# A change to a kernel

A Trainium2 kernel in raw Bass for eight cores. Each change is traced through the code before it is run; then its result is given, and at the end why.

## The inputs

From the reference program:

~~~python
kernel_name = 'mk_sandwich_d1_jaxref_2048_308333'
def setup_inputs(seed: int = 0):
    np.random.seed(seed)
    _w = jnp.asarray
    def _L0_attn_setup():
        import jax, jax.numpy as jnp
        import numpy as np
        B, S, DM = (2, 2048, 2048)
        H, KVH, HD = (16, 4, 128)
        REP = H // KVH
        ROPE_BASE = 10000.0
        EPS = 1e-06
        def _rope_tables(seq_len, dim):
            inv_freq = 1.0 / ROPE_BASE ** (jnp.arange(0, dim, 2, dtype=jnp.float32) / dim)
            t = jnp.arange(seq_len, dtype=jnp.float32)
            freqs = jnp.outer(t, inv_freq)
            emb = jnp.concatenate([freqs, freqs], -1)
            return (jnp.cos(emb), jnp.sin(emb))
        def _rotate_half(x):
            d = x.shape[-1] // 2
            return jnp.concatenate([-x[..., d:], x[..., :d]], axis=-1)
        key = jax.random.key(seed)
        k0, k1, k2, k3, k4 = jax.random.split(key, 5)
        w = lambda k, o, i: jax.random.normal(k, (o, i), jnp.float32) * (1.0 / np.sqrt(i))
        return {'x': jax.random.normal(k0, (B, S, DM), jnp.float32), 'Wq': w(k1, H * HD, DM), 'Wk': w(k2, KVH * HD, DM), 'Wv': w(k3, KVH * HD, DM), 'Wo': w(k4, DM, H * HD)}
    _L0_attn_in = _L0_attn_setup()
    def _L0_ffn_setup():
        import jax, jax.numpy as jnp
        import numpy as np
        EPS = 1e-08
        def _quantize(w):
            gamma = jnp.mean(jnp.abs(w))
            return jnp.clip(jnp.round(w / (gamma + EPS)), -1.0, 1.0)
        def _bitlinear(x, w):
            return jnp.matmul(x, _quantize(w).T)
        key = jax.random.key(seed)
        k1, k2, k3, k4 = jax.random.split(key, 4)
        d, h = (2048, 5632)
        x = jax.random.normal(k1, (4, 2048, d), dtype=jnp.float32)
        w1 = jax.random.normal(k2, (h, d), dtype=jnp.float32)
        w2 = jax.random.normal(k3, (h, d), dtype=jnp.float32)
        w3 = jax.random.normal(k4, (d, h), dtype=jnp.float32)
        return {'x': x, 'w1': w1, 'w2': w2, 'w3': w3}
    _L0_ffn_in = _L0_ffn_setup()
    _d = {
        "L0_attn_x": _L0_attn_in["x"],
        "L0_attn_Wq": _L0_attn_in["Wq"],
        "L0_attn_Wk": _L0_attn_in["Wk"],
        "L0_attn_Wv": _L0_attn_in["Wv"],
        "L0_attn_Wo": _L0_attn_in["Wo"],
        "L0_ffn_w1": _L0_ffn_in["w1"],
        "L0_ffn_w2": _L0_ffn_in["w2"],
        "L0_ffn_w3": _L0_ffn_in["w3"],
    }
    _x0 = _d["L0_attn_x"]
    _d["L0_attn_x"] = jax.random.normal(jax.random.fold_in(jax.random.key(seed), 1), (8, 2048, 2048), dtype=_x0.dtype)
    del _x0
    return _d
~~~

## The kernel

This version passes the check below. Parts that the changes do not touch are left out, as marked.

~~~python
import numpy as np
import ml_dtypes
from contextlib import ExitStack
import concourse.bass as bass
import concourse.mybir as mybir
from concourse.bass_utils import run_bass_kernel_spmd
from concourse.alu_op_type import AluOpType as OP
F32 = mybir.dt.float32
BF16 = mybir.dt.bfloat16
FP8 = mybir.dt.float8e4
AF = mybir.ActivationFunctionType
AXL = mybir.AxisListType
BF = ml_dtypes.bfloat16
S, D, HD = 2048, 2048, 128
NT = 16
HFF = 5632
NHC = HFF // 128
NW = HFF * D
EPS_LN, EPS_ATT, EPS_Q = 1e-5, 1e-6, 1e-8
NU = 80
LAG = 22
NPAIR = 44
ARENA_F32 = 52984
Q0 = 0
XN = 65536
KF = 131072
VT = 147456
RING = 163840
WB = 180224
CS = 188416
TMP = 196608
FIX = 208896
W3Q = 65536
TX = 65536
GATE = 114688
PU = KF + 6144
WS1 = KF
QS1 = VT
HIDO = VT + 8192
QS0 = 188416
WS0 = 196608
EARLY = 196608
W3T = 202752
SB = 204800
# ... lines 45 to 47 left out
OD = 40960
class Pieces:
    def __init__(self):
        self.rows = []
# ... lines 52 to 55 left out
        gam = iter(range(176))
        def put(place, eng, kind, idx):
            n = len(self.rows)
            self.rows.append((eng, kind, idx))
            self.at.setdefault(place, []).append(n)
            tot[eng] += 1
            self.cnt.append(dict(tot))
            if kind != "gam":
                self.cast[(kind, idx)] = tot[eng]
        def gamma(place, engs):
            for e in engs:
                k = next(gam, None)
                if k is not None:
                    put(place, e, "gam", k)
# ... lines 70 to 103 left out
        self.slot, self.use, self.prev = [], [], []
# ... lines 105 to 111 left out
    def of(self, place, eng):
        return [n for n in self.at.get(place, []) if self.rows[n][0] == eng]
PC = Pieces()
NPC = len(PC.rows)
NRA, NRD = PC.cnt[-1]["A"], PC.cnt[-1]["D"]
def q_unit(r):
    if r < 16:
        return r % 4, r // 4
    return 4 + 4 * ((r - 16) // 16) + r % 4, (r // 4) % 4
def upd_count(j):
    return 15 * (j // 16) + min(j % 16 + 1, 15)
PLAIN = [(0, 0), (0, 1), (0, 2), (1, 0), (1, 1), (1, 2), (0, 3), (1, 3)]
ORDER = [(1, 0), (6, 0), (5, 0), (1, 1), (6, 1), (5, 1), (7, 0), (2, 0), (4, 0), (7, 1), (3, 0),
         (2, 1), (4, 1), (3, 1)]
OUTS = [(1, 2), (0, 0), (1, 0), (1, 3), (0, 2), (0, 1), (1, 1), (0, 3)]
BANKS = {1: 0, 2: 0, 6: 1, 7: 1, 5: 2, 3: 2, 4: 3}
NCU = 8 + 14 * (NPAIR - 1)
def strip_of(p):
    return (p // 2) % 2, 2 * (p // 4) + p % 2
def done_u(m, prod, j):
    return 8 + 14 * (m - 1) + ORDER.index((prod, j)) + 1
def end_u(m):
    return 8 + 14 * m
def nth(m, j):
    return 2 * (m - 1) + j + 1
def hid_n(m, k, tb):
    return 8 * ((m - 1) // 2) + OUTS.index((k, tb)) + 1
def sig_n(m, k, tb):
    return 8 * (m // 2 - 1) + OUTS.index((k, tb)) + 1
G3_AT, Q3_AT = {}, {}
_k = 0
for _m in range(1, 19):
    G3_AT[_m] = list(range(_k, min(_k + (2 if _m % 2 else 3), NHC)))
    _k += len(G3_AT[_m])
P_G3 = 19
for _m in range(20, 42):
    Q3_AT[_m] = [2 * (_m - 20), 2 * (_m - 20) + 1]
G3_NTH, _c = {}, {0: 0, 1: 0}
for _m in G3_AT:
    for _k in G3_AT[_m]:
        _c[_m % 2] += 1
        G3_NTH[_k] = (_m % 2, _c[_m % 2])
class Strips:
    def __init__(self):
        self.rows = [("q", p) for p in range(4)]
        for m in range(1, NPAIR):
# ... lines 158 to 161 left out
        self.slot, self.use, self.prev = [], [], []
# ... lines 163 to 171 left out
        self.signs, c = {}, 0
        for row in self.rows:
# ... lines 174 to 176 left out
SC = Strips()
def build_nc():
    nc = bass.Bass("TRN2", target_bir_lowering=False)
    def ext(name, shape, dt=F32):
        return nc.dram_tensor(name, shape, dt, kind="ExternalInput").ap()
# ... lines 182 to 191 left out
    y = nc.dram_tensor("y", [S, D], F32, kind="ExternalOutput").ap()
    x1s = nc.dram_tensor("x1s", [S, D], F32, kind="Internal").ap()
    w3f = nc.dram_tensor("w3f", [NHC, 128, 2048], FP8, kind="Internal").ap()
    hids = nc.dram_tensor("hids", [8, 128, NHC, 256], BF16, kind="Internal").ap()
    with ExitStack() as ctx:
        big = ctx.enter_context(nc.sbuf_tensor("arena", [128, ARENA_F32], F32))
        psa = ctx.enter_context(nc.psum_tensor("psa", [128, 2048], F32))
        psb = ctx.enter_context(nc.psum_tensor("psb", [128, 2048], F32))
        arena = big[:]
        def sem(name):
            return ctx.enter_context(nc.semaphore(name))
        def f32(off, cols):
            return arena[:, off // 4:off // 4 + cols]
        def b16(off, cols):
            return arena[:, off // 4:off // 4 + cols // 2].bitcast(BF16)
        def f8(off, cols):
            return arena[:, off // 4:off // 4 + cols // 4].bitcast(FP8)
        def bank(k, c0=0, n=512):
            t = psa if k < 4 else psb
            return t[:, 512 * (k % 4) + c0:512 * (k % 4) + c0 + n]
        def bank16(k):
            return bank(k).bitcast(BF16)
        def after(eng, s, n):
            if n > 0:
                eng.wait_ge(s, n)
# ... lines 217 to 242 left out
        mv2, lnv2, rstd2 = col[:, 8:10], col[:, 10:11], col[:, 11:12]
        nmr = col[:, 12:13]
        eps_ln, eps_ln4, eps_at = col[:, 13:14], col[:, 14:15], col[:, 15:16]
        gsum = col[:, 16:19]
        thr = col[:, 20:26]
# ... lines 248 to 250 left out
        cring = [f32(RING + 8192 * n, 2048) for n in range(3)] + [f32(EARLY, 2048)]
        qop = [[b16(q + 4096 * k, 2048) for k in range(2)] for q in (QS0, QS1)]
        wsum = [[b16(w + 2048 * k, 1024) for k in range(3)] for w in (WS0, WS1)]
        sb = b16(SB, 2048)
        w3t = f8(W3T, 2048)
# ... lines 256 to 267 left out
        def strip(g, h):
            if g == 3:
                return b16([WB, WB + 4096, KF, KF + 4096][h], 2048)
            return b16(49152 + 4096 * h, 2048)
        def unit_strip(r):
            return strip(None if r < 16 else (r - 16) // 16, r % 4)
        def qchunk(g, i):
            return q_all[:, 4 * g:4 * g + 4, 128 * i:128 * i + 128]
        def hv(ap):
            return ap.rearrange("p (h t) -> p h t", t=128)
# ... lines 278 to 294 left out
        b_r1, b_nm, b_xb, b_x1 = sem("b_r1"), sem("b_nm"), sem("b_xb"), sem("b_x1")
        b_bn2, b_st2, b_ln2, b_r2 = sem("b_bn2"), sem("b_st2"), sem("b_ln2"), sem("b_r2")
# ... lines 297 to 299 left out
        c_sgn, c_q = sem("c_sgn"), sem("c_q")
        c_g3 = [sem("c_g3_dve"), sem("c_g3_act")]
        c_u, c_sig0, c_sig, c_hid = sem("c_u"), sem("c_sig0"), sem("c_sig"), sem("c_hid")
# ... lines 303 to 306 left out
        w_st = sem("w3_st")
# ... lines 308 to 310 left out
        h_first = sem("hid_first")
# ... lines 312 to 315 left out
        BR = [0, 1, 2, 7, 3, 4]
        PB = [1, 2, 0]
        def parts(t):
            return 4 if t == NT - 1 else 1
        ND = [sum(parts(t) for t in range(k)) for k in range(NT + 1)]
        block = ctx.enter_context(nc.Block())
        @block.sync
        def _(sp):
            def load_piece(n):
# ... lines 325 to 342 left out
                else:
                    sp.wait_ge(r_dve, PC.cnt[p]["D"])
                sp.dma_start(out=ring[sl], in_=src).then_inc(r_ld[sl], 16)
            def load_pieces(place):
                for n in PC.at.get(place, []):
                    load_piece(n)
# ... lines 349 to 359 left out
            def load_strip(n):
# ... lines 361 to 370 left out
                        sp.wait_ge(r_dve, NRD)
                    elif SC.slot[n] == 2:
                        sp.wait_ge(b_tr, 32)
                    else:
                        sp.wait_ge(b_u, 8)
                        sp.wait_ge(b_cp, 8)
                elif SC.rows[p][0] == "g":
                    who, c = G3_NTH[SC.rows[p][1]]
                    sp.wait_ge(c_g3[who], c)
                elif SC.rows[p][0] == "w":
                    sp.wait_ge(c_q, SC.signs[SC.rows[p]])
                else:
                    sp.wait_ge(c_sgn, SC.signs[SC.rows[p]])
                sl = SC.slot[n]
                sp.dma_start(out=cring[sl], in_=src).then_inc(s_ld[sl], 16)
            for i in range(NT):
                if i == 9:
                    load_strip(0)
                if i == 13:
                    load_strip(1)
                load_pieces(("b", i))
            for n in range(2, len(SC.rows)):
                load_strip(n)
            def load_x1(t):
                if t < 2:
                    sp.wait_ge(c_u, NCU)
                    sp.wait_ge(x1_st[t], 128)
                else:
                    sp.wait_ge(d_y, ND[t - 1])
                sp.dma_start(out=x1d[t % 2], in_=x1s[128 * t:128 * t + 128, :]).then_inc(x1_ld[t % 2], 16)
            sp.wait_ge(h_st[0], 16 * 20)
            sp.wait_ge(h_st[1], 16 * 20)
            sp.wait_ge(c_sgn, 2 * NHC + NHC)
            sp.wait_ge(c_g3[0], 44 - 18)
            sp.wait_ge(c_g3[1], 18)
            sp.dma_start(out=hbuf[0][:, 0:40], in_=hids[0, :, 0:40]).then_inc(h_first, 16)
            def load_w3(n, lo, hi):
                sp.dma_start(out=w3q[:, lo:hi], in_=w3f[lo:hi].rearrange("h p o -> p h o")).then_inc(w_ld[n], 16)
            sp.wait_ge(w_st, 16 * NHC)
            sp.wait_ge(c_u, done_u(NPAIR - 1, 5, 1))
            load_w3(0, 0, 8)
            load_w3(1, 8, 16)
            sp.wait_ge(c_u, done_u(NPAIR - 1, 4, 1))
            load_w3(2, 16, 24)
            sp.wait_ge(c_u, NCU)
            sp.wait_ge(c_hid, 4 * NHC)
            for n in range(3, 6):
                load_w3(n, 8 * n, min(8 * n + 8, NHC))
# ... lines 419 to 433 left out
        def _(pool):
# ... lines 435 to 442 left out
            for i in range(NT):
                pool.wait_ge(b_x1, i + 1)
                pool.dma_start(out=x1s[128 * i:128 * i + 128, :], in_=ob[i % 2]).then_inc(x1_st[i % 2], 16)
                if i + 2 < NT:
                    pool.dma_start(out=xr[i % 2], in_=x0[128 * (i + 2):128 * (i + 3), :]).then_inc(
                        xr_ld[i % 2], 16)
            def store_hid(m, k):
                hc = 2 * (m // 2) + k
                pool.wait_ge(c_hid, max(hid_n(m, k, tb) for tb in range(4)))
                pool.dma_start(out=hids[:, :, hc, :].rearrange("a p t -> p a t"),
                               in_=hout[k].rearrange("p (a t) -> p a t", t=256)).then_inc(h_st[k], 16)
            def store_w3(k):
                pool.wait_ge(c_q, SC.signs[("w", k)])
                pool.dma_start(out=w3f[k], in_=w3t).then_inc(w_st, 16)
            for m in range(1, NPAIR + 1):
                if m >= 2 and (m - 1) % 2 == 1:
                    store_hid(m - 1, 1)
                    store_hid(m - 1, 0)
                for k in Q3_AT.get(m - 1, [])[1:]:
                    store_w3(k)
                for k in Q3_AT.get(m, [])[:1]:
                    store_w3(k)
            for t in range(NT):
                n = D // parts(t)
                for k in range(parts(t)):
                    pool.wait_ge(d_y, ND[t] + k + 1)
                    pool.dma_start(out=y[128 * t:128 * t + 128, n * k:n * k + n],
                                   in_=od[t % 2][:, n * k:n * k + n]).then_inc(y_st[t % 2], 16)
        @block.tensor
        def _(pe):
            def transposes(src, banks, s, first_wait):
                for half in range(2):
                    first_wait(half)
                    for k in range(8):
                        d = 8 * half + k
                        mm = pe.transpose(bank16(banks[half])[:, 128 * k:128 * k + 128],
                                          src[:, 128 * d:128 * d + 128], ident)
                    mm.then_inc(s, 1)
            def t1(i):
                pe.wait_ge(a_xn, i + 1)
                if i == 0:
                    pe.wait_ge(c_ld, 16)
                def banks_free(half):
                    after(pe, a_xnt, 2 * (i - 2) + half + 1)
                transposes(xnb[i % 2], (4, 5) if i % 2 == 0 else (6, 7), a_tr, banks_free)
            def v_unit(i):
                pe.wait_ge(a_xnt, 2 * i + 2)
                if i == 0:
                    pe.wait_ge(r_act, PC.cast[("wv", 7)])
                after(pe, a_v, i - 1)
                for d in range(16):
                    mm = pe.matmul(bank((i + 1) % 2), xn_all[:, i // 4, d, 128 * (i % 4):128 * (i % 4) + 128],
                                   wvb[:, 512 * d:512 * d + 512], start=(d == 0), stop=(d == 15))
                mm.then_inc(a_pv, 1)
# ... lines 497 to 503 left out
            def unit_mms(r, d0, d1):
                w = unit_strip(r)
                tb = q_unit(r)[1]
                for d in range(d0, d1):
                    mm = pe.matmul(bank(PB[r % 3]), w[:, 128 * d:128 * d + 128], xn_all[:, tb, d],
                                   start=(d == 0), stop=False, skip_group_check=True)
                return mm
            def rot(r):
                pe.wait_ge(a_cs, r + 1)
                pe.matmul(bank(PB[r % 3]), perm, qs, start=False, stop=True,
                          skip_group_check=True).then_inc(a_rot, 1)
            def scores(j):
                g, i = j // 16, j % 16
                pe.wait_ge(a_fin, 16 + 16 * g + 4 * (i // 4) + 4)
                after(pe, t_m, j)
                pe.matmul(bank(3), kf_all[:, g, 128 * i:128 * i + 128], qchunk(g, i),
                          start=True, stop=True).then_inc(t_s, 1)
            def state(j):
                g, i = j // 16, j % 16
                if i == 15:
                    return
                pe.wait_ge(t_ke, j // 4 + 1)
                if j > 0:
                    pe.wait_ge(t_st, upd_count(j - 1))
                kt = ktok[(j // 4) % 2][:, 128 * (i % 4):128 * (i % 4) + 128]
                pe.matmul(bank(6, 0, 128), kt, v_all[:, i, 128 * g:128 * g + 128],
                          start=(i == 0), stop=False, skip_group_check=True)
                pe.matmul(bank(6, 128, 128), kt, ones,
                          start=False, stop=False, skip_group_check=True).then_inc(t_sc, 1)
            def num_den(j):
                g, i = j // 16, j % 16
# ... lines 535 to 548 left out
            def k_tokens(b):
                after(pe, t_ke, b)
                pe.wait_ge(a_fin, 16)
                for k in range(4):
                    i = 4 * (b % 4) + k
                    mm = pe.transpose(bank16(7)[:, 128 * k:128 * k + 128],
                                      kf_all[:, b // 4, 128 * i:128 * i + 128], ident)
                mm.then_inc(t_kt, 1)
# ... lines 557 to 582 left out
            def wo_mm(i, oc, b, u):
                return pe.matmul(bank(BR[u % 6]), q_all[:, oc, 128 * i:128 * i + 128],
                                 wo_t[:, oc, 512 * b:512 * b + 512], start=(oc == 0), stop=(oc == 15))
# ... lines 586 to 611 left out
            def t2(i, banks):
                pe.wait_ge(b_xn, i + 1)
                def banks_free(half):
                    after(pe, b_xnt, 2 * (i - 1) + half + 1)
                transposes(xn2[i % 2], banks, b_tr, banks_free)
# ... lines 617 to 637 left out
            def sum_mm(bk, w):
                pe.wait_ge(g_sum, w + 1)
                pe.matmul(bank(bk, 0, 1), onesf, gsum[:, w:w + 1], start=True, stop=True).then_inc(g_mm, 1)
# ... lines 641 to 661 left out
            def weights(m, prod):
                qa, qb = qop[m % 2]
                s1, s2, s4 = wsum[m % 2]
                return {1: qa[:, 0:1024], 2: qa[:, 1024:2048], 3: s4, 4: qb[:, 1024:2048], 5: s1, 6: s2,
                        7: qb[:, 0:1024]}[prod]
            def tokens(prod, j, d):
                if prod in (4, 5, 6):
                    return tx[{5: 1, 6: 2, 4: 4}[prod]][:, d, 512 * j:512 * j + 512]
                c = 512 * j + (1024 if prod in (3, 7) else 0)
                return q_all[:, d + (8 if prod in (2, 3) else 0), c:c + 512]
# ... lines 672 to 709 left out
            def ffn2_mm(t, b, hc):
                return pe.matmul(bank(4 * (t % 2) + b), hbuf[(t // 2) % 2][:, hc, 128 * (t % 2):128 * (t % 2) + 128],
                                 w3q[:, hc, 512 * b:512 * b + 512], start=(hc == 0), stop=(hc == NHC - 1))
            for t in range(NT):
# ... lines 714 to 730 left out
                if t == 1:
                    pe.wait_ge(c_hid, 4 * NHC)
                for b in range(4):
                    after(pe, d_cp, 4 * (t - 2) + b + 1)
# ... lines 735 to 738 left out
        def _(act):
            def use_pieces(place, lo=0, hi=9):
                for n in PC.of(place, "A")[lo:hi]:
                    _, kind, k = PC.rows[n]
                    act.wait_ge(r_ld[PC.slot[n]], 16 * PC.use[n])
                    src = ring[PC.slot[n]]
                    if kind == "gam":
                        act.activation(src, src, AF.Abs, accum_out=gcol[:, k:k + 1]).then_inc(r_act, 1)
                        continue
                    if kind == "wv":
                        dst = wvb[:, 1024 * k:1024 * k + 1024]
                    elif kind == "wk":
                        dst = strip(None, k // 2)[:, 1024 * (k % 2):1024 * (k % 2) + 1024]
                    elif kind == "wq":
                        g, h = k // 8, (k // 2) % 4
                        if g < 3:
                            act.wait_ge(a_p, 13 + 16 * g + h)
                        elif h < 2:
                            act.wait_ge(a_tr, 32)
                        else:
                            act.wait_ge(t_s, 32)
                        dst = strip(g, h)[:, 1024 * (k % 2):1024 * (k % 2) + 1024]
                    else:
                        act.wait_ge(a_p, 68 + 4 * (k // 8))
                        dst = wo_t[:, k // 2, 1024 * (k % 2):1024 * (k % 2) + 1024]
                    act.copy(dst, src).then_inc(r_act, 1)
            def rstd1(i):
                act.wait_ge(a_stat, i + 1)
                act.activation(lnv[i % 2], mv[i % 2][:, 1:2], AF.Ln, bias=eps_ln).then_inc(a_ln, 1)
                act.wait_ge(a_ln, i + 1)
                act.activation(rstd[i % 2], lnv[i % 2], AF.Exp, scale=-0.5).then_inc(a_rstd, 1)
            def evict1(i):
                for half in range(2):
                    act.wait_ge(a_tr, 2 * i + half + 1)
                    act.copy(xn_all[:, i // 4, 8 * half:8 * half + 8, 128 * (i % 4):128 * (i % 4) + 128],
                             hv(bank16((4 if i % 2 == 0 else 6) + half))).then_inc(a_xnt, 1)
            def copy_v(i):
                act.wait_ge(a_pv, i + 1)
                act.copy(v_all[:, i], bank((i + 1) % 2)).then_inc(a_v, 1)
# ... lines 778 to 791 left out
            def copy_qb(r):
                act.wait_ge(a_p, r + 1)
                after(act, a_cs, r - 1)
                act.copy(qb[r % 2], bank(PB[r % 3])).then_inc(a_qb, 1)
            def exp_r(r):
                act.wait_ge(a_rot, r + 1)
                after(act, a_fin, r)
                act.activation(ex, bank(PB[r % 3]), AF.Exp).then_inc(a_exp, 1)
            def recip(j):
                act.wait_ge(t_nd, j + 1)
                after(act, t_o, j)
                act.activation(rc, bank(5), AF.Ln, bias=eps_at).then_inc(t_ln, 1)
                act.wait_ge(t_ln, j + 1)
                act.activation(rc, rc, AF.Exp, scale=-1.0).then_inc(t_x, 1)
            for r in range(NU + 7):
                if 1 <= r <= NU:
# ... lines 808 to 813 left out
            def copy_o(i, b):
                u = 4 * i + b
                act.wait_ge(b_u, u + 1)
                if b == 0:
                    if i < 2:
                        act.wait_ge(t_s, 64)
                    else:
                        act.wait_ge(x1_st[i % 2], 16 * (i // 2))
                        act.wait_ge(b_xn, i - 1)
                act.copy(ob[i % 2][:, 512 * b:512 * b + 512], bank(BR[u % 6])).then_inc(b_cp, 1)
            def rstd_o(i):
                act.wait_ge(b_st1, i + 1)
                act.activation(lnv[0], mv[0][:, 1:2], AF.Ln, bias=eps_ln).then_inc(b_ln1, 1)
                act.wait_ge(b_ln1, i + 1)
                act.activation(rstd[0], lnv[0], AF.Exp, scale=-0.5).then_inc(b_r1, 1)
            def x_bias(i):
                act.wait_ge(b_nm, i + 1)
                act.wait_ge(xr_ld[i % 2], 16 * (i // 2 + 1))
                act.activation(xr[i % 2], xr[i % 2], AF.Identity, bias=nmr).then_inc(b_xb, 1)
            def rstd_x1(i):
                act.wait_ge(b_st2, i + 1)
                act.activation(lnv2, mv2[:, 1:2], AF.Ln, bias=eps_ln4, scale=4.0).then_inc(b_ln2, 1)
                act.wait_ge(b_ln2, i + 1)
                act.activation(rstd2, lnv2, AF.Exp, scale=-0.5).then_inc(b_r2, 1)
            def evict2(i):
                for half in range(2):
                    act.wait_ge(b_tr, 2 * i + half + 1)
                    act.copy(q_all[:, 8 * half:8 * half + 8, 128 * i:128 * i + 128],
                             hv(bank16(((5, 6) if i < 15 else (3, 7))[half]))).then_inc(b_xnt, 1)
            def signs(row):
                kind, k = row
                n = SC.n[row]
                c = SC.signs[row]
                act.wait_ge(s_ld[SC.slot[n]], 16 * SC.use[n])
                src = cring[SC.slot[n]]
                if kind == "q":
                    m = k // 2
                    w = m % 2
                    if k % 2 == 0 and m < 2:
                        act.wait_ge(g_thr, m + 1)
                    if m == 1:
                        act.wait_ge(b_x1, 15)
                    elif m >= 2:
                        act.wait_ge(c_u, end_u(m - 2))
                    dst = qop[m % 2][k % 2]
                else:
                    w = 2
                    if k == 0:
                        act.wait_ge(g_thr, 3)
                if kind == "q":
                    act.activation(dst, src, AF.Sign, bias=thr[:, 2 * w:2 * w + 1])
                after(act, c_q, c - 1)
                b = 2 * w + (1 if kind == "q" else 0)
                act.activation(sb, src, AF.Sign, bias=thr[:, b:b + 1]).then_inc(c_sgn, 1)
            for b in range(4):
                copy_o(0, b)
            use_pieces(("b", 0))
            for i in range(1, NT + 1):
                rstd_o(i - 1)
                x_bias(i - 1)
                if i >= 2:
                    evict2(i - 2)
                if i in (12, 14, 16):
# ... lines 877 to 885 left out
            def sigmoid0(k, tb):
                act.wait_ge(c_u, PLAIN.index((k, tb)) + 1)
                act.activation(gate[k][tb], bank(4 * k + tb), AF.Sigmoid).then_inc(c_sig0, 1)
            def keep_p1(m, j):
                act.wait_ge(c_u, done_u(m, 1, j))
                if m == 1:
                    act.wait_ge(x1_st[1], 128)
                    act.wait_ge(x1_st[0], 128)
                    act.wait_ge(b_xn, 16)
                elif m % 2 == 0:
                    act.wait_ge(c_hid, hid_n(m - 1, 1, 2 + j))
                else:
                    act.wait_ge(s_u3, nth(m - 1, j))
                act.copy(p1[j], bank(4 * j)).then_inc(s_p1, 1)
            def sigmoid(m, k, tb):
                if m % 2:
                    return
                j = tb % 2
                if (k, tb // 2) == (0, 0):
                    act.wait_ge(c_u, done_u(m, 2, j))
                    act.wait_ge(c_hid, hid_n(m - 1, k, tb))
                    src = bank(4 * j)
                else:
                    made = {(1, 1): s_c22, (1, 0): s_c21, (0, 1): s_c12}[(k, tb // 2)]
                    act.wait_ge(made, nth(m, j))
                    src = gate[k][tb]
                act.activation(gate[k][tb], src, AF.Sigmoid).then_inc(c_sig, 1)
            def abs_sum(k):
                n = SC.n[("g", k)]
                act.wait_ge(s_ld[SC.slot[n]], 16 * SC.use[n])
                src = cring[SC.slot[n]]
                act.activation(src, src, AF.Abs, accum_out=gcol[:, 176 + k:177 + k]).then_inc(c_g3[1], 1)
            sigmoid0(0, 0)
            signs(("q", 3))
# ... lines 920 to 922 left out
            for m in range(1, NPAIR):
# ... lines 924 to 928 left out
                    signs(("q", 2 * m + 2))
                keep_p1(m, 1)
                if m + 1 < NPAIR:
                    signs(("q", 2 * m + 3))
                if w3:
                    signs(("w", w3[0]))
                sigmoid(m, 1, 2)
                sigmoid(m, 0, 0)
                sigmoid(m, 1, 0)
                if w3:
                    signs(("w", w3[1]))
                for k, tb in OUTS[3:7]:
                    sigmoid(m, k, tb)
                if m % 2 == 1:
                    for k in G3_AT.get(m, []):
                        abs_sum(k)
            def copy_d(t, b):
                act.wait_ge(d_u, 4 * t + b + 1)
                if b == 0:
                    after(act, y_st[t % 2], 16 * (t // 2))
                    if t < 2:
                        act.wait_ge(c_u, NCU)
                act.copy(od[t % 2][:, 512 * b:512 * b + 512], bank(4 * (t % 2) + b)).then_inc(d_cp, 1)
            def rstd_d(t):
                act.wait_ge(d_st, t + 1)
                act.activation(lnv[0], mv[0][:, 1:2], AF.Ln, bias=eps_ln).then_inc(d_ln, 1)
                act.wait_ge(d_ln, t + 1)
                act.activation(rstd[0], lnv[0], AF.Exp, scale=-0.5).then_inc(d_r, 1)
            def bias_d(t):
                act.wait_ge(d_nm, t + 1)
                act.wait_ge(x1_ld[t % 2], 16 * (t // 2 + 1))
                n = D // parts(t)
                for c in range(0, D, n):
                    act.activation(x1d[t % 2][:, c:c + n], x1d[t % 2][:, c:c + n], AF.Identity,
                                   bias=nmr).then_inc(d_xb, 1)
            for t in range(NT + 1):
                if t < NT:
# ... lines 966 to 973 left out
        def _(dve):
# ... lines 975 to 979 left out
            def use_pieces(place, lo=0, hi=9):
                for n in PC.of(place, "D")[lo:hi]:
                    k = PC.rows[n][2]
                    dve.wait_ge(r_ld[PC.slot[n]], 16 * PC.use[n])
                    dve.reduce_sum(gcol[:, k:k + 1], ring[PC.slot[n]], axis=AXL.X,
                                   apply_absolute_value=True).then_inc(r_dve, 1)
            def bn(src, st_, b, s):
                return dve.bn_stats(st_[:, 6 * b:6 * b + 6], src[:, 512 * b:512 * b + 512]).then_inc(s, 1)
            def stat1(i):
                dve.wait_ge(x_ld[i % 4], 16 * (i // 4 + 1))
                for b in range(4):
                    bn(xb[i % 4], stats[i % 2], b, a_bn)
                dve.wait_ge(a_bn, 4 * i + 4)
                dve.bn_aggr(mv[i % 2], stats[i % 2]).then_inc(a_stat, 1)
            def norm1(i):
                dve.wait_ge(a_rstd, i + 1)
                after(dve, a_tr, 2 * (i - 1))
                dve.tensor_scalar(xnb[i % 2], xb[i % 4], mv[i % 2][:, 0:1], rstd[i % 2],
                                  OP.subtract, OP.mult).then_inc(a_xn, 1)
# ... lines 999 to 1006 left out
            def cos_sin(r):
                tb = q_unit(r)[1]
                if r == 0:
                    dve.wait_ge(cs_ld, 32)
                dve.wait_ge(a_qb, r + 1)
                dve.tensor_tensor(bank(PB[r % 3]), bank(PB[r % 3]), cos_t[:, 512 * tb:512 * tb + 512], OP.mult)
                after(dve, a_rot, r)
                dve.tensor_tensor(qs, qb[r % 2], sin_t[:, 512 * tb:512 * tb + 512], OP.mult).then_inc(a_cs, 1)
            def clip(r):
                dve.wait_ge(a_exp, r + 1)
                dve.tensor_scalar(ex, ex, 1.0, None, OP.min).then_inc(a_min, 1)
            def elu1(r):
                sidx, tb = q_unit(r)
                if r == 48:
                    dve.wait_ge(r_act, PC.cnt[PC.last_wide]["A"])
                dst = (kf_all[:, sidx] if sidx < 4 else q_all[:, sidx - 4])[:, 512 * tb:512 * tb + 512]
                dve.wait_ge(a_min, r + 1)
                dve.scalar_tensor_tensor(dst, bank(PB[r % 3]), 1.0, ex, OP.add, OP.max).then_inc(a_fin, 1)
            def masked(j):
                dve.wait_ge(t_s, j + 1)
                after(dve, t_nd, j - 1)
                dve.tensor_tensor(hv(sm[j % 2]), hv(bank(3)),
                                  mask[:, None, :].to_broadcast([128, 4, 128]), OP.mult).then_inc(t_m, 1)
            def state_copy(j):
                if j % 16 == 15:
                    return
                dve.wait_ge(t_sc, upd_count(j))
                after(dve, t_nd, j)
                dve.tensor_copy(st[j % 2], bank(6, 0, 256)).then_inc(t_st, 1)
            def attn_out(j):
                dve.wait_ge(t_x, j + 1)
                dve.tensor_tensor(qchunk(j // 16, j % 16), hv(bank(4)), hv(rc), OP.mult).then_inc(t_o, 1)
            def k_tokens(b):
                dve.wait_ge(t_kt, b + 1)
                after(dve, t_sc, upd_count(4 * b - 5) if b >= 2 else 0)
                dve.tensor_copy(ktok[b % 2], bank16(7)[:, 0:512]).then_inc(t_ke, 1)
# ... lines 1043 to 1060 left out
            def stat_o(i, b):
                dve.wait_ge(b_cp, 4 * i + b + 1)
                bn(ob[i % 2], stats[0], b, b_bn)
            def aggr_o(i):
                dve.wait_ge(b_bn, 4 * i + 4)
                dve.bn_aggr(mv[0], stats[0]).then_inc(b_st1, 1)
            def neg_mean(i):
                dve.wait_ge(b_r1, i + 1)
                dve.tensor_scalar(nmr, mv[0][:, 0:1], rstd[0], -1.0, OP.mult, OP.mult).then_inc(b_nm, 1)
            def x1_tile(i):
                dve.wait_ge(b_xb, i + 1)
                dve.scalar_tensor_tensor(ob[i % 2], ob[i % 2], rstd[0], xr[i % 2],
                                         OP.mult, OP.add).then_inc(b_x1, 1)
                dve.wait_ge(b_x1, i + 1)
                for b in range(4):
                    bn(ob[i % 2], stats[1], b, b_bn2)
                dve.wait_ge(b_bn2, 4 * i + 4)
                dve.bn_aggr(mv2, stats[1]).then_inc(b_st2, 1)
            def threshold(w, bk, n):
                dve.wait_ge(g_mm, n)
                dve.tensor_scalar(thr[:, 2 * w:2 * w + 1], bank(bk, 0, 1), 0.5 / NW, 0.5 * EPS_Q,
                                  OP.mult, OP.add)
                dve.tensor_scalar(thr[:, 2 * w + 1:2 * w + 2], bank(bk, 0, 1), -0.5 / NW, -0.5 * EPS_Q,
                                  OP.mult, OP.add).then_inc(g_thr, 1)
            def norm2(i):
                dve.wait_ge(b_r2, i + 1)
                if i >= 2:
                    dve.wait_ge(b_tr, 2 * (i - 1))
                else:
                    dve.wait_ge(a_p, NU)
                dve.tensor_scalar(xnb[i % 2], ob[i % 2], mv2[:, 0:1], rstd2,
                                  OP.subtract, OP.mult).then_inc(b_xn, 1)
            def add_plain(k):
                dve.wait_ge(c_sgn, k + 1)
                dve.tensor_tensor(qop[0][k], qop[0][k], sb, OP.add).then_inc(c_q, 1)
            for b in range(3):
                stat_o(0, b)
            use_pieces(("b", 0))
            for i in range(1, NT + 1):
                if i == 12:
                    threshold(0, 5, 1)
                stat_o(i - 1, 3)
                aggr_o(i - 1)
                neg_mean(i - 1)
# ... lines 1105 to 1118 left out
                if i == 15:
                    dve.wait_ge(r_act, NRA)
                    dve.wait_ge(r_dve, NRD)
                    dve.reduce_sum(gsum[:, 1:2], gcol[:, 88:176], axis=AXL.X).then_inc(g_sum, 1)
                if i == 9:
                    last = max(n for n in range(NPC) if PC.rows[n][1:] == ("gam", 87))
                    dve.wait_ge(r_act, PC.cnt[last]["A"])
                    dve.wait_ge(r_dve, PC.cnt[last]["D"])
                    dve.reduce_sum(gsum[:, 0:1], gcol[:, 0:88], axis=AXL.X).then_inc(g_sum, 1)
            def add_signs(row):
                dve.wait_ge(c_sgn, SC.signs[row])
                dst = qop[(row[1] // 2) % 2][row[1] % 2]
                dve.tensor_tensor(dst, dst, sb, OP.add).then_inc(c_q, 1)
            def ternary(row):
                dve.wait_ge(c_sgn, SC.signs[row])
                after(dve, w_st, 16 * row[1])
                dve.scalar_tensor_tensor(w3t, cring[SC.slot[SC.n[row]]], thr[:, 4:5], sb,
                                         OP.is_gt, OP.min, saturate=False).then_inc(c_q, 1)
            def s12(m):
                qa, qb = qop[m % 2]
                s1, s2, _ = wsum[m % 2]
                dve.wait_ge(c_q, SC.signs[("q", 2 * m + 1)])
                if m == 1:
                    dve.wait_ge(x1_st[0], 128)
                dve.tensor_tensor(s1, qb[:, 0:1024], qb[:, 1024:2048], OP.add).then_inc(w_s1, 1)
                dve.wait_ge(w_s1, m)
                dve.tensor_tensor(s2, s1, qa[:, 0:1024], OP.subtract).then_inc(w_s2, 1)
            def s34(m):
                qa, qb = qop[m % 2]
                _, s2, s4 = wsum[m % 2]
                dve.tensor_tensor(qb[:, 0:1024], qa[:, 0:1024], qb[:, 0:1024], OP.subtract).then_inc(c_w, 1)
                dve.wait_ge(w_s2, m)
                dve.tensor_tensor(s4, qa[:, 1024:2048], s2, OP.subtract).then_inc(c_w, 1)
            def t124(j):
                def quarter(k, n):
                    return q_all[:, 8 * k:8 * k + 8, 1024 * n + 512 * j:1024 * n + 512 * j + 512]
                def block(k):
                    return tx[k][:, :, 512 * j:512 * j + 512]
                if j == 0:
                    dve.wait_ge(b_u, 64)
                dve.wait_ge(b_xnt, 24 + 8 * j)
                dve.tensor_tensor(block(1), quarter(0, 1), quarter(0, 0), OP.subtract).then_inc(s_t, 1)
                dve.wait_ge(s_t, 3 * j + 1)
                dve.tensor_tensor(block(2), quarter(1, 1), block(1), OP.subtract).then_inc(s_t, 1)
                dve.wait_ge(s_t, 3 * j + 2)
                dve.tensor_tensor(block(4), block(2), quarter(1, 0), OP.subtract).then_inc(s_t, 1)
            def t3(j):
                dve.wait_ge(s_t, 6)
                dve.wait_ge(c_u, (6, 8)[j])
                c = 1024 + 512 * j
                dve.tensor_tensor(q_all[:, 0:8, c:c + 512], q_all[:, 8:16, c:c + 512], q_all[:, 0:8, c:c + 512],
                                  OP.subtract).then_inc(s_t, 1)
            def sum_u2(m, j):
                dve.wait_ge(c_u, done_u(m, 6, j))
                dve.wait_ge(s_p1, nth(m, j))
                if m % 2 == 0:
                    dve.wait_ge(c_hid, hid_n(m - 1, 0, 2 + j))
                elif m > 1:
                    dve.wait_ge(s_c12, nth(m - 1, j))
                dve.tensor_tensor(u2[j], bank(4 * j + 1), p1[j], OP.add).then_inc(s_u2, 1)
            def sum_u3(m, j):
                dve.wait_ge(c_u, done_u(m, 7, j))
                last = m if j else m - 1
                if last % 2:
                    dve.wait_ge(c_hid, hid_n(last, 1, 1 - j))
                elif last:
                    dve.wait_ge(s_c21, nth(last, 1 - j))
                dve.tensor_tensor(u3, bank(4 * j + 1), p1[j], OP.add).then_inc(s_u3, 1)
            def out22(m, j):
                dve.wait_ge(s_u3, nth(m, j))
                dst = p1[j] if m % 2 else gate[1][2 + j]
                if m % 2 == 0:
                    dve.wait_ge(c_hid, hid_n(m - 1, 1, 2 + j))
                dve.tensor_tensor(dst, bank(4 * j + 2), u3, OP.add).then_inc(s_c22, 1)
            def out21(m, j):
                dve.wait_ge(c_u, done_u(m, 4, j))
                dst = u3 if m % 2 else gate[1][j]
                if m % 2:
                    dve.wait_ge(s_c22, nth(m, j))
                else:
                    dve.wait_ge(c_hid, hid_n(m - 1, 1, j))
                dve.tensor_tensor(dst, u3, bank(4 * j + 3), OP.subtract).then_inc(s_c21, 1)
            def out12(m, j):
                dve.wait_ge(c_u, done_u(m, 3, j))
                dst = u2[j] if m % 2 else gate[0][2 + j]
                dve.wait_ge(s_u2, nth(m, j))
                if m % 2 == 0:
                    dve.wait_ge(c_hid, hid_n(m - 1, 0, 2 + j))
                dve.tensor_tensor(dst, bank(4 * j + 2), u2[j], OP.add).then_inc(s_c12, 1)
            def hidden(m, k, tb):
                if m % 2 == 0:
                    return
                j = tb % 2
                if (k, tb // 2) == (0, 0):
                    dve.wait_ge(c_u, done_u(m, 2, j))
                    src = bank(4 * j)
                else:
                    made, src = {(1, 1): (s_c22, p1[j]), (1, 0): (s_c21, u3), (0, 1): (s_c12, u2[j])}[(k, tb // 2)]
                    dve.wait_ge(made, nth(m, j))
                if m == 1:
                    dve.wait_ge(c_sig0, 8)
                else:
                    dve.wait_ge(c_sig, sig_n(m - 1, k, tb))
                    dve.wait_ge(h_st[k], 16 * (m // 2))
                dve.tensor_tensor(hout[k][:, 512 * tb:512 * tb + 512], src, gate[k][tb], OP.mult).then_inc(c_hid, 1)
            def abs_sum(m, n0, n1):
                if m % 2:
                    return
                for k in G3_AT.get(m, [])[n0:n1]:
                    n = SC.n[("g", k)]
                    dve.wait_ge(s_ld[SC.slot[n]], 16 * SC.use[n])
                    dve.reduce_sum(gcol[:, 176 + k:177 + k], cring[SC.slot[n]], axis=AXL.X,
                                   apply_absolute_value=True).then_inc(c_g3[0], 1)
            t124(0)
            add_signs(("q", 2))
            add_signs(("q", 3))
            s12(1)
            s34(1)
            t124(1)
            t3(0)
            t3(1)
            for m in range(1, NPAIR + 1):
                if m >= 2:
                    out12(m - 1, 1)
                    hidden(m - 1, 0, 3)
                if m == NPAIR:
                    break
                sum_u2(m, 0)
                for k in Q3_AT.get(m - 1, [])[1:]:
                    ternary(("w", k))
                if m + 1 < NPAIR:
                    add_signs(("q", 2 * m + 2))
                sum_u2(m, 1)
                if m + 1 < NPAIR:
                    add_signs(("q", 2 * m + 3))
                    s12(m + 1)
                sum_u3(m, 0)
                out22(m, 0)
                if m + 1 < NPAIR:
                    s34(m + 1)
                hidden(m, 1, 2)
                hidden(m, 0, 0)
                out21(m, 0)
                abs_sum(m, 0, 1)
# ... lines 1263 to 1265 left out
                for k in Q3_AT.get(m, [])[:1]:
                    ternary(("w", k))
                hidden(m, 1, 3)
                out12(m, 0)
                hidden(m, 0, 2)
                hidden(m, 0, 1)
                out21(m, 1)
                hidden(m, 1, 1)
                abs_sum(m, 1, 3)
                if m == P_G3 - 1:
                    dve.wait_ge(c_g3[0], 26)
                    dve.wait_ge(c_g3[1], 18)
                    dve.reduce_sum(gsum[:, 2:3], gcol[:, 176:220], axis=AXL.X).then_inc(g_sum, 1)
                if m == P_G3 - 1:
                    threshold(2, 3, 3)
            def stat_d(t, b):
                dve.wait_ge(d_cp, 4 * t + b + 1)
                bn(od[t % 2], stats[0], b, d_bn)
            def finish(t):
                dve.wait_ge(d_bn, 4 * t + 4)
                dve.bn_aggr(mv[0], stats[0]).then_inc(d_st, 1)
                dve.wait_ge(d_r, t + 1)
                dve.tensor_scalar(nmr, mv[0][:, 0:1], rstd[0], -1.0, OP.mult, OP.mult).then_inc(d_nm, 1)
                n = D // parts(t)
                for k in range(parts(t)):
                    dve.wait_ge(d_xb, ND[t] + k + 1)
                    dve.scalar_tensor_tensor(od[t % 2][:, n * k:n * k + n], od[t % 2][:, n * k:n * k + n],
                                             rstd[0], x1d[t % 2][:, n * k:n * k + n],
                                             OP.mult, OP.add).then_inc(d_y, 1)
            for t in range(NT):
                for b in range(4):
                    stat_d(t, b)
                finish(t)
    return nc
def _host_pack(Wq, Wk, Wv, Wo, w1, w2, w3):
    f = lambda a: np.asarray(a, np.float32)
    wqkT = np.concatenate([f(Wk), f(Wq)], 0)
# ... lines 1303 to 1327 left out
def kernel(L0_attn_x, L0_attn_Wq, L0_attn_Wk, L0_attn_Wv, L0_attn_Wo,
           L0_ffn_w1, L0_ffn_w2, L0_ffn_w3):
    x = np.ascontiguousarray(np.asarray(L0_attn_x, np.float32))
    wqk, wvp, wop, w1p, w2p, w3p = _host_pack(L0_attn_Wq, L0_attn_Wk, L0_attn_Wv, L0_attn_Wo,
                                              L0_ffn_w1, L0_ffn_w2, L0_ffn_w3)
    cos, sin, cst = _tables()
    nc = build_nc()
    shared = dict(wqk=wqk, wv=wvp, wo=wop, w1s=w1p, w2s=w2p, w3s=w3p, cosd=cos, sind=sin, cst=cst)
    in_maps = [dict(x0=np.ascontiguousarray(x[c]), **shared) for c in range(8)]
    res = run_bass_kernel_spmd(nc, in_maps, core_ids=list(range(8)))
    return np.stack([np.asarray(r["y"], np.float32) for r in res.results], 0)
~~~

## The check

Each version is built for the chip and then run in the instruction-level simulator with its race detector on. The run must end, and the outputs must be finite and agree with the reference within bounds. A version can fail by a data race, a semaphore race, a deadlock, NaN or inf, wrong values, a read of memory that it has not written, or a refusal by the build. The simulator fills memory that was never written with NaN and refuses most reads of bytes that still belong to an earlier tile.

## Change 1, to the kernel above

~~~diff
--- before.py
+++ after.py
@@ -144,8 +144,10 @@
     G3_AT[_m] = list(range(_k, min(_k + (2 if _m % 2 else 3), NHC)))
     _k += len(G3_AT[_m])
 P_G3 = 19
+_k = 0
 for _m in range(20, 42):
-    Q3_AT[_m] = [2 * (_m - 20), 2 * (_m - 20) + 1]
+    Q3_AT[_m] = list(range(_k, _k + (1 if _m % 2 else 3)))
+    _k += len(Q3_AT[_m])
 G3_NTH, _c = {}, {0: 0, 1: 0}
 for _m in G3_AT:
     for _k in G3_AT[_m]:
@@ -377,10 +379,8 @@
                 elif SC.rows[p][0] == "g":
                     who, c = G3_NTH[SC.rows[p][1]]
                     sp.wait_ge(c_g3[who], c)
-                elif SC.rows[p][0] == "w":
+                else:
                     sp.wait_ge(c_q, SC.signs[SC.rows[p]])
-                else:
-                    sp.wait_ge(c_sgn, SC.signs[SC.rows[p]])
                 sl = SC.slot[n]
                 sp.dma_start(out=cring[sl], in_=src).then_inc(s_ld[sl], 16)
             for i in range(NT):
@@ -400,7 +400,7 @@
                 sp.dma_start(out=x1d[t % 2], in_=x1s[128 * t:128 * t + 128, :]).then_inc(x1_ld[t % 2], 16)
             sp.wait_ge(h_st[0], 16 * 20)
             sp.wait_ge(h_st[1], 16 * 20)
-            sp.wait_ge(c_sgn, 2 * NHC + NHC)
+            sp.wait_ge(c_q, 2 * NHC + NHC)
             sp.wait_ge(c_g3[0], 44 - 18)
             sp.wait_ge(c_g3[1], 18)
             sp.dma_start(out=hbuf[0][:, 0:40], in_=hids[0, :, 0:40]).then_inc(h_first, 16)
@@ -458,9 +458,9 @@
                 if m >= 2 and (m - 1) % 2 == 1:
                     store_hid(m - 1, 1)
                     store_hid(m - 1, 0)
-                for k in Q3_AT.get(m - 1, [])[1:]:
+                for k in Q3_AT.get(m - 1, [])[2:]:
                     store_w3(k)
-                for k in Q3_AT.get(m, [])[:1]:
+                for k in Q3_AT.get(m, [])[:2]:
                     store_w3(k)
             for t in range(NT):
                 n = D // parts(t)
@@ -832,7 +832,7 @@
                 act.activation(xr[i % 2], xr[i % 2], AF.Identity, bias=nmr).then_inc(b_xb, 1)
             def rstd_x1(i):
                 act.wait_ge(b_st2, i + 1)
-                act.activation(lnv2, mv2[:, 1:2], AF.Ln, bias=eps_ln4, scale=4.0).then_inc(b_ln2, 1)
+                act.activation(lnv2, mv2[:, 1:2], AF.Ln, bias=eps_ln).then_inc(b_ln2, 1)
                 act.wait_ge(b_ln2, i + 1)
                 act.activation(rstd2, lnv2, AF.Exp, scale=-0.5).then_inc(b_r2, 1)
             def evict2(i):
@@ -851,20 +851,12 @@
                     w = m % 2
                     if k % 2 == 0 and m < 2:
                         act.wait_ge(g_thr, m + 1)
-                    if m == 1:
-                        act.wait_ge(b_x1, 15)
-                    elif m >= 2:
-                        act.wait_ge(c_u, end_u(m - 2))
-                    dst = qop[m % 2][k % 2]
                 else:
                     w = 2
                     if k == 0:
                         act.wait_ge(g_thr, 3)
-                if kind == "q":
-                    act.activation(dst, src, AF.Sign, bias=thr[:, 2 * w:2 * w + 1])
                 after(act, c_q, c - 1)
-                b = 2 * w + (1 if kind == "q" else 0)
-                act.activation(sb, src, AF.Sign, bias=thr[:, b:b + 1]).then_inc(c_sgn, 1)
+                act.activation(sb, src, AF.Sign, bias=thr[:, 2 * w:2 * w + 1]).then_inc(c_sgn, 1)
             for b in range(4):
                 copy_o(0, b)
             use_pieces(("b", 0))
@@ -935,10 +927,12 @@
                 sigmoid(m, 1, 2)
                 sigmoid(m, 0, 0)
                 sigmoid(m, 1, 0)
-                if w3:
+                if w3[1:]:
                     signs(("w", w3[1]))
                 for k, tb in OUTS[3:7]:
                     sigmoid(m, k, tb)
+                if w3[2:]:
+                    signs(("w", w3[2]))
                 if m % 2 == 1:
                     for k in G3_AT.get(m, []):
                         abs_sum(k)
@@ -1092,7 +1086,7 @@
                                   OP.subtract, OP.mult).then_inc(b_xn, 1)
             def add_plain(k):
                 dve.wait_ge(c_sgn, k + 1)
-                dve.tensor_tensor(qop[0][k], qop[0][k], sb, OP.add).then_inc(c_q, 1)
+                dve.scalar_tensor_tensor(qop[0][k], cring[3], thr[:, 0:1], sb, OP.is_gt, OP.min).then_inc(c_q, 1)
             for b in range(3):
                 stat_o(0, b)
             use_pieces(("b", 0))
@@ -1125,15 +1119,22 @@
                     dve.wait_ge(r_act, PC.cnt[last]["A"])
                     dve.wait_ge(r_dve, PC.cnt[last]["D"])
                     dve.reduce_sum(gsum[:, 0:1], gcol[:, 0:88], axis=AXL.X).then_inc(g_sum, 1)
-            def add_signs(row):
+            def ternary(row):
+                kind, k = row
+                n = SC.n[row]
                 dve.wait_ge(c_sgn, SC.signs[row])
-                dst = qop[(row[1] // 2) % 2][row[1] % 2]
-                dve.tensor_tensor(dst, dst, sb, OP.add).then_inc(c_q, 1)
-            def ternary(row):
-                dve.wait_ge(c_sgn, SC.signs[row])
-                after(dve, w_st, 16 * row[1])
-                dve.scalar_tensor_tensor(w3t, cring[SC.slot[SC.n[row]]], thr[:, 4:5], sb,
-                                         OP.is_gt, OP.min, saturate=False).then_inc(c_q, 1)
+                if kind == "w":
+                    w, dst = 2, w3t
+                    after(dve, w_st, 16 * k)
+                else:
+                    m = k // 2
+                    w, dst = m % 2, qop[m % 2][k % 2]
+                    if m == 1:
+                        dve.wait_ge(b_x1, 15)
+                    elif m >= 2:
+                        dve.wait_ge(c_u, end_u(m - 2))
+                dve.scalar_tensor_tensor(dst, cring[SC.slot[n]], thr[:, 2 * w:2 * w + 1], sb, OP.is_gt, OP.min,
+                                         saturate=False if kind == "w" else None).then_inc(c_q, 1)
             def s12(m):
                 qa, qb = qop[m % 2]
                 s1, s2, _ = wsum[m % 2]
@@ -1230,8 +1231,8 @@
                     dve.reduce_sum(gcol[:, 176 + k:177 + k], cring[SC.slot[n]], axis=AXL.X,
                                    apply_absolute_value=True).then_inc(c_g3[0], 1)
             t124(0)
-            add_signs(("q", 2))
-            add_signs(("q", 3))
+            ternary(("q", 2))
+            ternary(("q", 3))
             s12(1)
             s34(1)
             t124(1)
@@ -1244,13 +1245,13 @@
                 if m == NPAIR:
                     break
                 sum_u2(m, 0)
-                for k in Q3_AT.get(m - 1, [])[1:]:
+                for k in Q3_AT.get(m - 1, [])[2:]:
                     ternary(("w", k))
                 if m + 1 < NPAIR:
-                    add_signs(("q", 2 * m + 2))
+                    ternary(("q", 2 * m + 2))
                 sum_u2(m, 1)
                 if m + 1 < NPAIR:
-                    add_signs(("q", 2 * m + 3))
+                    ternary(("q", 2 * m + 3))
                     s12(m + 1)
                 sum_u3(m, 0)
                 out22(m, 0)
@@ -1272,6 +1273,8 @@
                 out21(m, 1)
                 hidden(m, 1, 1)
                 abs_sum(m, 1, 3)
+                for k in Q3_AT.get(m, [])[1:2]:
+                    ternary(("w", k))
                 if m == P_G3 - 1:
                     dve.wait_ge(c_g3[0], 26)
                     dve.wait_ge(c_g3[1], 18)
~~~

### Trace

Step 1. The hunks in order.
- `Q3_AT`: even m from 20 to 41 gets three w3 rows, odd m gets one.
- `load_strip`: for a previous q row, the slot-free wait moves from `c_sgn` to `c_q`.
- `hbuf[0]` load: `c_sgn` 132 becomes `c_q` 132.
- Pool: the `store_w3` split moves from one to two rows in the same trip.
- `rstd_x1`: `scale=4.0` and `eps_ln4` go, and `eps_ln` comes in.
- `signs`: the ACT write of `qop` goes, with its `b_x1`/`end_u` waits. `sb` now takes `thr[:, 2w]`.
- ACT loop: `w3[1:]` is guarded, and a third sign follows `OUTS[3:7]`.
- `add_plain`: `scalar_tensor_tensor` from `cring[3]`, `thr[:, 0:1]` and `sb` into `qop[0][k]`.
- `ternary` serves q and w rows. Calls are renamed, and w rows 0, 1 and 2 get three places on DVE.

Step 2. Row count. From m=20 to 41 there are 11 even trips of 3 and 11 odd trips of 1, which makes 44 = NHC. m=20 takes k 0..2, m=21 takes 3, m=22 takes 4..6, m=40 takes 40..42, m=41 takes 43. Each k occurs once. The lines of `Strips.__init__` that put these rows into `SC.rows` are left out.

Step 3. Arithmetic. `threshold` puts +t in column 2w and -t in 2w+1. The old q result was Sign(x+t)+Sign(x-t), which is -2, 0 or 2. The new one is min(x>t, Sign(x+t)): x>t gives min(1,1)=1; |x|<t gives min(0,1)=0; x<-t gives min(0,-1)=-1. The operand halves.

Does the other factor double? The old rstd2 was (4·var+4·eps)^-0.5, half of (var+eps)^-0.5, if `eps_ln4` is 4·eps as its name says. The new `bias=eps_ln` without scale gives the full value. A factor of two is exact in bf16, and the weight sums `s1`, `s2`, `s4` are small integers. The products keep their old values; both w1 and w2 rows pass through the same code.

Step 4. Thresholds read on DVE. `add_plain` reads `thr[:, 0:1]`, written by DVE's first `tensor_scalar`, which has no increment. The Trainium skill warns that a DVE read directly after a DVE write can be stale. Here `add_plain(0)` waits `c_sgn` 1, whose ACT producer waited `g_thr` 1, raised by the later `tensor_scalar`. For q row 2, `act.wait_ge(g_thr, m + 1)` asks 2 before the sign, and `ternary` waits for that sign. For w rows `g_thr` 3 holds. All three columns are covered.

Step 5. Source bytes. DVE now reads `cring` for q rows. Arrival: `signs` waits `s_ld[slot]`, then raises `c_sgn`, and DVE waits for it. Overwrite: the next load into the slot waits `c_q >= SC.signs[p]`, raised by the DVE reader. The ACT reader finished before it, since DVE waited on it.

Is `cring[3]` the slot of rows 0 and 1? The assignment is left out, but the ring region of slots 0 to 2 is in use until late in phase b, whereas row 0 is loaded at i=9, and EARLY is the only region named for that. WS0 at 196608 lies over EARLY; its first writer is `s12(2)` on DVE, behind `c_q` of row 5, long after both readings.

Step 6. `qop` bytes. The removed ACT waits reappear in `ternary`: `b_x1` 15 for m=1, and `c_u >= end_u(m-2)` for m>=2. At trip 1, DVE handles q row 4 (m=2) and waits `end_u(0)`=8. At trip 20, row 42 (m=21) waits `end_u(19)`=274; `sum_u2(20,0)` has already asked for `done_u(20,6,0)`, above 274. So the wait cannot block, and PE has finished pair m-2. DVE's own `s12` and `s34` of pair m-2 read that buffer an iteration earlier. For rows 0 and 1, QS0 lies over the cos/sin area, and the old `add_plain` already wrote here at this place.

Step 7. `sb` order. ACT waits `c_q >= c-1` before each sign, so one row is in flight. At an even trip ACT signs q, q, w0, w1, w2. DVE does q, q, w0, w1, and then w2 in trip m+1 after `sum_u2(m+1,0)` and before q row 2(m+1)+2. The orders match row for row.

Step 8. Cycle through w rows at m=20? ACT's w1 sign waits for DVE's w0, which needs the w0 sign and `w_st` 0. The sigmoids between need `s_c22` and `s_c21` at j=0, made by DVE ahead of w0. ACT's w2 sign waits for DVE's w1, placed after `out21(20,1)`, whose producer is PE plus earlier DVE work. DVE's w2 then waits `w_st` 32. Pool stores w0 and w1 in trip 20 and w2 in trip 21 before row 3. `store_hid(19,*)` in trip 20 needs `hidden(19,0,3)`, which DVE does at the head of trip 20. In trip 21 no `store_hid` precedes w2. At m=41 one row, k=43, waits `w_st` 688, the store of k=42 at Pool's trip 41. No loop appears.

Step 9. Does moving SP's wait to `c_q` stall SP? At i=13 `load_strip(1)` now wants `c_q` 1, so `add_plain(0)`, before the pieces of ("b", 13). A loop would need DVE to consume those pieces before `add_plain(0)`, or ACT before the sign of row 0. That call and its neighbouring `use_pieces` are left out; ACT's (12, 14, 16) group, also left out, presumably signs row 0 at 12. The printed lines show no cycle, but this is the thinnest point. In the main loop, DVE's q rows depend only on signs and finished pairs.

Step 10. Last `c_q` total: 88 q rows + 44 w rows = 132 = 2·44+44. The `hbuf` load therefore follows the last DVE read of the ring.

Step 11. Legality. The new operation has the form of the passing w3 one: fp32 SBUF source, a [128,1] fp32 scalar, bf16 `sb`; the output is bf16 instead of FP8. All operands start at partition 0, so the quadrant hazard of the Trainium skill does not arise. `saturate=None` for q rows looks like the argument's default, which `add_plain` uses by omission.

Step 12. Weighing. Arithmetic, slot release, `qop` reuse and the w3 pipeline all close, mostly on printed lines. The riskiest new access is DVE's read of the strip in `cring`, closed by the `c_q` wait in `load_strip`. The residual doubt is the unseen place of `add_plain(0)`. The forecast is a pass.

Verdict before the run: it passes the check (chance of passing: 83 in 100).

### Result

The version passed the check. It also gave the right result on a Trainium2 chip.

## Why change 1 passed

A near version failed with a data race:

~~~text
RaceCondition: Single-core race (core 0)
READ(arena) without proper synchronization with prior op WRITE(arena) that updates hid_first to 16, but this READ only waited on hid_first >= 0. The prior op is SDMA packets on HWDGE queue of SP (qSPDynamicHW) engines 0,1,2,3,4,5,6,7,8,9,10,11,12,13,14,15 (#435 on engine 0).
Prior Instruction I-918 :  SP DMACopy out=[dt.bfloat16@arena_set+81920:[[105968, 128], [1, 10240]]] in=[dt.bfloat16@hids_set:[[11264, 128], [1, 10240]]] queue=qSPDynamicHW mode=Copy oob_is_err=True cce_op=AluOpType.bypass single_packet=False ant_dge_precooked=True  update:S[hid_first]+=16
[cut]
~~~

From that version to this one:

~~~diff
--- before.py
+++ after.py
@@ -401,5 +401,5 @@
             sp.wait_ge(h_st[0], 16 * 20)
             sp.wait_ge(h_st[1], 16 * 20)
-            sp.wait_ge(c_sgn, 2 * NHC + NHC)
+            sp.wait_ge(c_q, 2 * NHC + NHC)
             sp.wait_ge(c_g3[0], 44 - 18)
             sp.wait_ge(c_g3[1], 18)
~~~

The riskiest place is the end of the strip ring. Q rows from 2 on are now quantised by DVE's `ternary`, which reads `cring[...]` after ACT's sign; earlier, DVE's `add_signs` read only `dst` and `sb`.

The last strip is q row 87, signed in trip 42. Its sign raises `c_sgn` to 132 while DVE's read is still to come. `sp.wait_ge(c_q, 2 * NHC + NHC)` asks for 132 = 88 + 44 increments, so `hbuf[0]` is loaded after the final read.

The near version differs from this one in that line alone, which there reads `c_sgn`. Its message names the SP copy that raises `hid_first`. The offset 81920, in bf16 elements, is byte 163840 = `RING`; 10240 elements are 20480 bytes, covering strips 0, 1 and half of 2. The unordered reader is cut off; likely it is DVE's `ternary` of row 87.

In the starting kernel `c_sgn` sufficed: the sign of row 87 first waits `c_q` 131, so every w row had been read, and for q rows ACT was the reader. The deciding rule, that a load must wait until the last reader is known to be done, here by that reader's own increment, comes from the code and the message.

The trace in hindsight. Step 10 decided it: `c_q` 132 puts the `hbuf` load behind the last DVE read. Step 12 named DVE's read of `cring` as the riskiest access but said that the wait in `load_strip` closes it; for the last strips, which no later strip load follows, only the wait before the `hbuf[0]` load does. False is step 6, "read that buffer an iteration earlier": `s12(19)` and `s34(19)` run in trip 18 and row 42 is written in trip 20, two trips later; the conclusion stands. Left-out lines or a guess carried steps 3 (the fill of `eps_ln4`), 5 (the slot of rows 0 and 1), 9 (the place of `add_plain(0)`, "presumably signs row 0 at 12") and 11 (the default of `saturate`). The simulator pass shows that none of these broke the check, though not each guess itself; the chip run gave the right result too.

To carry over. When a buffer's last read moves to another engine, check every later overwrite of those bytes, also loads of a different tensor into the region, and see that each waits for an increment that covers the new reader.
